# A change to a kernel

A Trainium2 kernel in raw Bass. Each change is traced through the code before it is run; then its result is given, and at the end why.

## The inputs

The reference program's inputs, by name, type and shape:

~~~text
x: float32 [12500, 32]
src: int32 [200000]
dst: int32 [200000]
edge_attr_10: float32 [200000, 10]
edge_attr_3: float32 [200000, 3]
edge_attr_32: float32 [200000, 32]
edge_weight: float32 [200000]
L0_gnn_W1: float32 [96, 64]
L0_gnn_b1: float32 [64]
L0_gnn_W2: float32 [64, 32]
L0_gnn_b2: float32 [32]
L1_gnn_attn_w: float32 [64]
L2_gnn_W1: float32 [10, 16]
L2_gnn_W2: float32 [16, 896]
L3_gnn_W1: float32 [32, 64]
L3_gnn_b1: float32 [64]
L3_gnn_W2: float32 [64, 32]
L3_gnn_b2: float32 [32]
~~~

## The kernel

This version passes the check below. Parts that the changes do not touch are left out, as marked.

~~~python
from contextlib import ExitStack
import numpy as np
import concourse.bass as bass
from concourse import mybir
P = 128
N, E, F = 12500, 200000, 32
NP_REAL = 125
NT = N // NP_REAL
NPAD = P * NT
JC = 56
NCH = 28
J = JC * NCH
EP = P * J
HALF = NCH // 2
G = 4
NG = JC // G
# ... lines 17 to 23 stand in the diff
BIG = 1.0e38
# ... lines 25 to 30 stand in the diff
ACT = mybir.ActivationFunctionType
AX = mybir.AxisListType
F32 = mybir.dt.float32
I32 = mybir.dt.int32
BF16 = mybir.dt.bfloat16
def after(eng, sem, value):
    if isinstance(value, int) and value <= 0:
        return
    eng.wait_ge(sem, value)
class Steps:
    def __init__(self, eng, sem, base=0):
        self.eng, self.sem, self.base, self.k = eng, sem, base, 0
    def done(self, ins):
        self.k += 1
        ins.then_inc(self.sem, 1)
# ... lines 46 to 48 left out
def graph_kernel(nc, d, out):
    with ExitStack() as ctx:
        def sb(name, shape, dt=F32):
            return ctx.enter_context(nc.sbuf_tensor(name, shape, dt))
        sems = {}
        def sem(name):
            if name not in sems:
                sems[name] = ctx.enter_context(nc.semaphore(name))
            return sems[name]
        def dram(name, shape, dt=F32):
            return nc.dram_tensor(name, shape, dt).ap()
        spread = dram("spread", (EP + NPAD, F))
        spread1 = dram("spread1", (EP + NPAD, 1))
        end_table = dram("end_table", (NPAD, 1), I32)
        table = {0: dram("table0", (NPAD, F)), 1: dram("table1", (NPAD, AW)),
                 2: dram("table2", (NPAD, F)), 3: dram("table3", (NPAD, F)),
                 4: dram("table4", (NPAD, F))}
        width = {0: F, 1: RW, 2: F, 3: F, 4: F}
# ... lines 67 to 74 stand in the diff
        fetched = sb("fetched", [P, NT * RW])
        att = sb("att", [P, NT * AW])
        zin = sb("zin", [P, 2, JC * ZW])
        zout = sb("zout", [P, 2, JC * RW])
        keep = sb("keep", [P, J])
        pen = sb("pen", [P, J])
        ea = sb("ea", [P, 6, J])
        dst0 = sb("dst0", [P, 1], I32)
        idx = sb("idx", [P, 2, JC], I32)
# ... lines 84 to 103 left out
        carry_in = sb("carry_in", [P, F])
# ... lines 105 to 108 left out
        before = once[:, 0:P]
# ... lines 110 to 114 left out
        w01 = sb("w01", [3 * F, 64])
# ... lines 116 to 118 left out
        aw = sb("aw", [P, 2 * F])
        w31 = sb("w31", [F, 64])
# ... lines 121 to 146 stand in the diff
            return zout[:, b, 0:JC * w].rearrange("p (j w) -> p j w", w=w)
        def orow_flat(b, w):
            return zout[:, b, 0:JC * w]
        def hold(eng, semaphore, value):
# ... lines 151 to 158 stand in the diff
                    step(0, b, b, s)
            with eng.Fori(1, HALF - 1) as i:
                for b in range(2):
                    for s in range(NG):
                        step(i, b, 2 * i + b, s)
            for b in range(2):
                for s in range(NG):
                    step(HALF - 1, b, NCH - 2 + b, s)
            for s in range(lags):
                step(HALF, 0, NCH, s)
        def behind(i, b, c, s, lag):
            if s >= lag:
                return None if isinstance(c, int) and c == NCH else (i, b, c, s - lag)
            if isinstance(c, int) and c == 0:
                return None
            return (i if b == 1 else i - 1, 1 - b, c - 1, s - lag + NG)
# ... lines 175 to 179 left out
                    body(i, b, 2 * i + b)
        def cols(c):
# ... lines 182 to 189 stand in the diff
                 for k in width}
        att3 = att[:, :].rearrange("p (t w) -> p t w", w=AW)
        scratch = att[:, 0:NT * F].rearrange("p (t w) -> p t w", w=F)
        dst_i, prev_i, next_i = (fetched[:, 0:J].bitcast(I32), fetched[:, J:2 * J].bitcast(I32),
                                 zout[:, :, :].rearrange("p b w -> p (b w)")[:, 0:J].bitcast(I32))
        block = ctx.enter_context(nc.Block())
        @block.sync
        def _(sp):
            for dst, src in ((dst_i, d["dst"][1:1 + EP]), (prev_i, d["dst"][0:EP]),
                             (next_i, d["dst"][2:2 + EP])):
                sp.dma_start(dst, src.rearrange("(p j) -> p j", j=J)).then_inc(sem("dst_loaded"), 16)
# ... lines 201 to 216 left out
            def store_table(k, tile):
                if k == 4:
                    sp.wait_ge(sem("out_copied3"), NT // G)
                else:
                    sp.wait_ge(sem("table_ready"), k + 1)
                sp.dma_start(table[k].rearrange("(p t) w -> p (t w)", t=NT), tile
                             ).then_inc(sem("table_stored"), 16)
            def load_idx(k, b, c):
                sp.dma_start(idx[:, b], d["src"][:, cols(c)]).then_inc(sem(f"idx_loaded{b}"), 16)
            def store_rows(k, i, b, c):
                hold(sp, sem("scanned"), NCH * k + c + 1)
# ... lines 228 to 236 left out
            def spread_rows(b, c):
                return spread[0:EP].rearrange("(p j) w -> p j w", j=J)[:, cols(c), :]
# ... lines 239 to 246 left out
                    sp.wait_ge(sem("spread"), 16 * NT * 1)
# ... lines 248 to 254 left out
                hold(sp, sem("score_copied"), c - 1)
# ... lines 256 to 268 left out
            sp.wait_ge(sem("spread"), 16 * NT * 2)
            sp.wait_ge(sem("table_ready"), 2)
# ... lines 271 to 274 left out
            def body1b(i, b, c):
                if isinstance(i, int) and b == 0:
                    sp.wait_ge(sem("score_copied"), NCH)
                hold(sp, sem("weighted"), c - 1)
# ... lines 279 to 283 left out
            store_rows(1, HALF - 1, 1, NCH - 1)
            sp.wait_ge(sem("scanned"), 2 * NCH)
# ... lines 286 to 302 stand in the diff
            chunks(sp, body2)
            store_rows(2, HALF - 1, 0, NCH - 2)
            store_rows(2, HALF - 1, 1, NCH - 1)
            for k in (3, 4):
                store_table(k, h[:, :, :].rearrange("p t f -> p (t f)"))
                def body3(i, b, c):
                    hold(sp, sem("scanned"), NCH * k + c - 1)
# ... lines 310 to 317 left out
        def _(pool):
            def take(dst, src, index):
                return pool.indirect_dma_start(out=dst, out_offset=None, in_=src,
                                               in_offset=bass.IndirectOffsetOnAxis(ap=index, axis=0))
# ... lines 322 to 333 stand in the diff
                w = width[k]
                for b in range(2):
                    pool.wait_ge(sem(f"stored{b}"), 16 * HALF * (k + 1))
                take(fix[:, 0:w], rows[k], fix_idx[:, 0:1]).then_inc(sem("fix_fetched"), 16)
# ... lines 338 to 340 left out
                for t in range(NT):
                    take(fetch[k][:, t, :], rows[k], end_idx[:, t:t + 1]).then_inc(sem("fetched"), 16)
            def spread_nodes(k, tile, where, first, w):
                pool.wait_ge(sem("table_ready"), k + 1)
                for t in range(NT):
                    put(where, start_idx[:, t:t + 1], tile(t)).then_inc(sem("spread"), 16)
                pool.wait_ge(sem("table_stored"), 16 * (k + 1))
                take(first, table[k], dst0[:, 0:1]).then_inc(sem("first"), 16)
            pool.wait_ge(sem("start_idx_ready"), 1)
            pool.wait_ge(sem("filled"), 16 * (1 + F + len(width)))
            pool.wait_ge(sem("end_table_stored"), 16)
# ... lines 352 to 369 stand in the diff
            def copy(dst, src):
                return act.activation(dst, src, ACT.Copy)
# ... lines 372 to 378 left out
            def body0(i, b, c):
                for s in range(NG + 2):
                    n = c * NG + s
# ... lines 382 to 388 stand in the diff
                        after(act, sem("out0"), m - 1)
                        act.activation(hid[0:64, g % 2, :], bank[2 + g % 2][0:64, :], ACT.Relu,
                                       bias=b01[:, 0:1]).then_inc(sem("relu0"), 1)
                    if s >= 2:
                        m, g = n - 2, s - 2
                        act.wait_ge(sem("out0"), m + 1)
                        if g == 0:
                            after(act, sem("scanned"), c - 1)
# ... lines 397 to 403 left out
            def body1(i, b, c):
                hold(act, sem(f"gathered1_{b}"), 16 * JC * (i + 1))
                copy(ea[:, 0, cols(c)], zrow(b, AW)[:, :, F]).then_inc(sem("score_copied"), 1)
# ... lines 407 to 412 left out
            def split_high(b, c, v):
# ... lines 414 to 425 stand in the diff
                v = s // 2 + 1
                return (b, c, v) if v < NV else (1 - b, c + 1, 0)
            def step2(i, b, c, s):
                nxt = next_split(i, b, c, s)
                if nxt and s % 2 == 0:
# ... lines 431 to 463 stand in the diff
                after(act, sem("hidden3"), g - 1)
                copy(tz[0:F, g % 2, 0:512], bank[g % 2][0:F, :]).then_inc(sem("transposed_copied3"), 1)
                act.wait_ge(sem("hidden3"), g + 1)
                after(act, sem("out3"), g - 1)
# ... lines 468 to 470 left out
        def _(pe):
            pe.wait_ge(sem("consts_loaded"), 16 * len(consts))
            def hist(i, b):
                hh = 2 * i + b
                pe.wait_ge(sem("hot"), hh + 1)
                for k in range(HC):
                    first = isinstance(i, int) and b == 0 and k == 0
                    ins = pe.matmul(bank[7][:, 0:NT], hot[:, b * HC + k, 0:P], hot[:, b * HC + k, P:P + NT],
# ... lines 479 to 493 left out
                pe.wait_ge(sem("scanned"), NCH * (k + 1))
# ... lines 495 to 497 left out
            def body0(i, b, c):
                for s in range(NG + 2):
                    n = c * NG + s
                    if s < NG:
                        if s == 0:
                            pe.wait_ge(sem(f"gathered0_{b}"), 16 * JC * (i + 1))
                            pe.wait_ge(sem(f"loaded0_{b}"), 32 * (i + 1))
                            pe.wait_ge(sem("spread_done0"), c + 1)
                        after(pe, sem("transposed_copied0"), n - 1)
                        for j in range(G):
                            ins = pe.transpose(bank[s % 2][0:ZW, j * P:(j + 1) * P],
                                               zrow(b, ZW)[:, s * G + j, :], ident[:, :])
                        ins.then_inc(sem("transposed0"), 1)
                    if 1 <= s <= NG:
# ... lines 512 to 518 stand in the diff
                        pe.wait_ge(sem("relu0"), m + 1)
                        after(pe, sem("out_copied0"), m - 1)
                        for j in range(G):
                            ins = pe.matmul(bank[4 + g % 2][:, j * F:(j + 1) * F],
                                            hid[0:64, g % 2, j * P:(j + 1) * P], w02[:, :],
                                            start=True, stop=True)
                        ins.then_inc(sem("out0"), 1)
            chunks(pe, body0)
            turn_carry(0)
            for m in range(2):
                pe.wait_ge(sem("max_end"), m + 1)
                pe.transpose(bank[0][0:1, 0:P], c1[:, :], ident[:, :]).then_inc(sem("max_turned"), 1)
# ... lines 531 to 556 stand in the diff
                    if s % 2 == 0:
                        pe.wait_ge(sem("split2"), c * NV + s // 2 + 1)
# ... lines 559 to 594 stand in the diff
                pe.wait_ge(sem("update3"), 1)
                after(pe, sem("transposed_copied3"), g - 1)
                for j in range(G):
                    ins = pe.transpose(bank[g % 2][0:F, j * P:(j + 1) * P], scratch[:, g * G + j, :], ident[:, :])
                ins.then_inc(sem("transposed3"), 1)
                pe.wait_ge(sem("transposed_copied3"), g + 1)
                after(pe, sem("relu3"), g - 1)
# ... lines 602 to 604 left out
                after(pe, sem("out_copied3"), g - 1)
                for j in range(G):
                    ins = pe.matmul(bank[4 + g % 2][:, j * F:(j + 1) * F], hid[0:64, g % 2, j * P:(j + 1) * P],
                                    w32[:, :], start=True, stop=True)
                ins.then_inc(sem("out3"), 1)
            turn_carry(4)
        @block.vector
        def _(dve):
            order = [0]
            def link(ins):
                order[0] += 1
                ins.then_inc(sem("dve_order"), 1)
                dve.wait_ge(sem("dve_order"), order[0])
            def mark(ins, name, value=1):
                ins.then_inc(sem(name), 1)
                dve.wait_ge(sem(name), value)
# ... lines 621 to 625 left out
            scan = dve.tensor_tensor_scan
# ... lines 627 to 647 left out
            mark(ts(fix[:, 0:RW], kcols[:, :], -1.0, BIG, ALU.add, ALU.mult), "marks_ready", 2)
            mark(ts(c3[:, :], c3[:, :], -1.0, BIG, ALU.add, ALU.mult), "marks_ready", 3)
# ... lines 650 to 660 stand in the diff
                for k in range(HC):
                    col = (hh * HC + k)
                    at = slice(col, col + 1) if isinstance(col, int) else bass.ds(col, 1)
                    ts(hot[:, b * HC + k, 0:P], iota_b[:, :], ea[:, 1, at], None, ALU.is_equal)
                    ins = ts(hot[:, b * HC + k, P:P + NT], iota_b[:, 0:NT], ea[:, 2, at], None, ALU.is_equal)
                ins.then_inc(sem("hot"), 1)
# ... lines 667 to 671 left out
            dve.wait_ge(sem("hot_used"), J // HC)
# ... lines 673 to 686 left out
            mark(tt(start_idx[:, :], n1[:, :], dump_n[:, :], ALU.add), "start_idx_ready")
            dve.wait_ge(sem("marks_turned"), 3)
# ... lines 689 to 700 stand in the diff
                link(ts(c2[:, :], c1[:, :], plimit[:, 0:1], None, ALU.is_lt))
                link(tt(c2[:, :], c2[:, :], keep[:, 0:1], ALU.mult))
# ... lines 703 to 729 left out
            def segment_part(k, w, b, c, marks, op0, op1, src, part):
                o = orow(b, w)
                if k == 2 and part == 0:
                    dve.wait_ge(sem("combined2"), c + 1)
                for f in range(part * (w // 2), w if part else w // 2):
                    ins = scan(o[:, :, f], marks[:, cols(c)], src[:, :, f], carry[:, f:f + 1], op0, op1)
                if part == 1:
                    ins.then_inc(sem("scan_steps"), 1)
                    dve.wait_ge(sem("scan_steps"), NCH * k + c + 1)
                    dve.tensor_copy(carry[:, 0:w], o[:, JC - 1, :]).then_inc(sem("scanned"), 1)
                    dve.wait_ge(sem("scanned"), NCH * k + c + 1)
            def spread_rows(k, i, b, c, z):
# ... lines 742 to 758 stand in the diff
                    body(i, 0, c - 1)
                elif not isinstance(i, int):
# ... lines 761 to 766 left out
            def max0(i, b, c):
                dve.wait_ge(sem("out_copied0"), NG * (c + 1))
# ... lines 769 to 787 left out
            mark(dve.tensor_reduce(att3[:, :, F + 1], temp, AX.X, ALU.add), "table_ready", 2)
            dve.wait_ge(sem("score_copied"), NCH)
            dve.wait_ge(sem("spread1_loaded"), 16)
            dve.wait_ge(sem("first"), 32)
# ... lines 792 to 845 left out
            link(tt(ea[:, 2], vec[:, :, 2], ea[:, 5], ALU.mult))
# ... lines 847 to 853 stand in the diff
            def combine2(i, b, c, part):
# ... lines 855 to 861 stand in the diff
                    for k in range(3):
                        ins = tt(v[:, :, 8 * k:8 * k + 8], e[:, :, 16:24], unit(k, c, 8), ALU.mult)
                    ins.then_inc(sem("combine_steps2"), 1)
# ... lines 865 to 867 left out
                else:
                    dve.wait_ge(sem("combine_steps2"), 2 * c + 2)
                    for k in range(3):
                        tt(o[:, :, 8 + k:F:3], v[:, :, 8 * k:8 * k + 8], e[:, :, 8:16], ALU.mult)
# ... lines 872 to 920 stand in the diff
                if 9 <= s < 12 and not last:
# ... lines 922 to 928 left out
            for part in range(4):
                spread_part(2, 0, 0, 0, zrow(0, ZW), part)
            for part in range(3):
# ... lines 932 to 938 stand in the diff
                segment_part(2, F, 1, NCH - 1, keep, ALU.mult, ALU.add, orow(1, F), part)
# ... lines 940 to 946 left out
            def convolve(k):
                link(dve.memset(carry[:, :], 0.0))
                def body(i, b, c):
                    dve.wait_ge(sem(f"gathered{k}_{b}"), 16 * JC * (i + 1))
# ... lines 951 to 970 left out
def kernel(**inputs):
# ... lines 972 to 977 left out
    arrays = {
# ... lines 979 to 987 left out
        "b02": np.tile(a["L0_gnn_b2"].reshape(1, F), (P, 1)),
        "aw": np.tile(a["L1_gnn_attn_w"].reshape(1, 2 * F), (P, 1)),
# ... lines 990 to 1014 stand in the diff
    arrays["dump_n"] = (EP + np.arange(NPAD)).astype(np.float32).reshape(P, NT)
    arrays["plimit"] = ((r + 1) * J).astype(np.float32)[:, None]
    arrays["iota"] = np.tile(r.astype(np.float32)[None], (P, 1))
    arrays = {k: np.ascontiguousarray(v) for k, v in arrays.items()}
# ... lines 1019 to 1025 left out
~~~

## The check

Each version is built for the chip and then run in the instruction-level simulator with its race detector on. The run must end, and the outputs must be finite and agree with the reference within bounds. A version can fail by a data race, a semaphore race, a deadlock, NaN or inf, wrong values, a read of memory that it has not written, or a refusal by the build. The simulator fills memory that was never written with NaN and refuses most reads of bytes that still belong to an earlier tile. The race detector takes semaphore waits and drains, with what follows from them, as order. Queue order serves between TensorE's matmuls and transposes, except in the row-tile case below; on another engine it does not order a compute instruction's write after an earlier compute instruction's read, whatever the distance. It also counts as data races, when nothing orders them, two engines on one PSUM bank and 32-partition quadrant, reads included; two matmuls from different row tiles of one tiling mode into one bank and quadrant; and two Pool instructions in which different Q7 cores both read or both write the same 16 partitions, the cores being counted from each operand's start partition. A wait on an engine's compute instruction covers its earlier compute instructions. Most reads of SBUF or PSUM bytes last written under another tensor's name are refused, padding included.

## Change 1, to the kernel above

~~~diff
--- before.py
+++ after.py
@@ -17,7 +17,11 @@
 V = 2 * G
 NV = JC // V
 ZW = 96
+ZQ, ZS, ZV, ZA = 8, 24, 56, 80
 ZE = 90
+NA = 3 * P
+NB = 3 * P + 16
+WN = NA + 2 * NB
 AW = 34
 RW = 33
 HC = 14
@@ -25,6 +29,7 @@
 EPS = 1e-5
 TANH_GAIN = 1.593
 PW_S, PW_V = 0.17677669529663687, 0.25
+W121 = 1.5 ** 0.5
 ALPHA = 2.0 ** 0.5 / 10.0 ** 0.5 / 4.0
 LEAKY = 0.01
 ALU = mybir.AluOpType
@@ -67,8 +72,8 @@
         rows = {k: dram(f"rows{k}", (EP + P, width[k])) for k in width}
         stash = dram("stash", (EP, AW))
         x = sb("x", [P, NT, F])
-        prod_f = sb("prod", [P, 2 * 7 * 512])
-        prod = prod_f[:, :].rearrange("p (b a e) -> p b a e", b=2, a=7)
+        prod_f = sb("prod", [P, NT * F + J + 2 * P + NT])
+        prod = prod_f[:, 0:4 * 768].rearrange("p (b w) -> p b w", b=4)
         h = prod_f[:, 0:NT * F].rearrange("p (t f) -> p t f", f=F)
         zero = prod_f[:, NT * F:NT * F + J]
         hot = prod_f[:, 0:HC * (P + NT)].bitcast(BF16).rearrange("p (k w) -> p k w", w=P + NT)
@@ -121,26 +126,28 @@
         w32 = sb("w32", [64, F])
         b31 = sb("b31", [64, 1])
         b32 = sb("b32", [P, F])
-        w1_parts = sb("w1_parts", [ZW, 3, P], BF16)
-        sel = sb("sel", [ZW, 10, P], BF16)
+        wz = [sb(f"wz{q}", [P, WN], BF16) for q in range(2)]
         ident_b = sb("ident_b", [P, P], BF16)
-        wa = sb("wa", [P, 4, 24])
-        wd = sb("wd", [16, P])
-        we = sb("we", [16, P])
-        sumw = sb("sumw", [P, 8])
-        tz = sb("tz", [ZW, 2, 768])
+        tz = sb("tz", [P, 2, 768])
         hid = sb("hid", [P, 2, 512])
-        dw = sb("dw", [P, 2, 512])
+        dst_rows = sb("dst_rows", [P, JC * F])
         qtemp = sb("qtemp", [P, 2 * JC * 16])
-        tz_b = tz[:, :, :].rearrange("p b w -> p (b w)").bitcast(BF16).rearrange("p (b w) -> p b w", b=2)
-        parts = ea[:, 4:6, :].rearrange("p a j -> p (a j)")[:, 0:2 * V * 144].bitcast(BF16).rearrange(
-            "p (b j s k f) -> p b j s k f", b=2, j=V, s=3, k=3)
-        rest = pen[:, 0:V * ZW].rearrange("p (j s f) -> p j s f", j=V, s=3)
-        sel_f = prod_f[0:ZW, 0:10 * P].rearrange("p (a m) -> p a m", a=10)
-        w1_f = prod_f[0:ZW, 10 * P:11 * P]
-        w1_r = prod_f[0:ZW, 11 * P:12 * P]
+        tz_b = tz[:, :, :].rearrange("p b w -> p (b w)").bitcast(BF16).rearrange(
+            "p (b j s e) -> p b j s e", b=2, j=G, s=3)
+        parts = ea[:, 4:6, :].rearrange("p a j -> p (a j)")[:, 0:2 * V * 192].bitcast(BF16).rearrange(
+            "p (b j k f) -> p b j k f", b=2, j=3 * V, k=4)
+        rest = pen[:, 0:V * ZW].rearrange("p (j f) -> p j f", f=32)
+        w_f, w_sub = prod_f[:, 0:WN], prod_f[:, WN:WN + 2 * NB]
+        w_rest = prod_f[:, WN + 2 * NB:2 * WN + 2 * NB]
+        w121 = prod_f[:, 2 * WN + 2 * NB:2 * WN + 2 * NB + 1]
         eo = [t[:, 0:JC * 48].rearrange("p (j w) -> p j w", w=48) for t in (att, fetched)]
-        bank = [ctx.enter_context(nc.psum_tensor(f"bank{i}", [P, 512], F32)) for i in range(8)]
+        psum = ctx.enter_context(nc.psum_tensor("psum", [P, 8 * 512], F32))
+        bank = [psum[:, 512 * i:512 * (i + 1)] for i in range(8)]
+        y = psum[:, :].rearrange("p (j a w) -> p j a w", j=G, a=2)
+        turned01 = psum[:, :].bitcast(BF16).rearrange("p (j a w) -> p j a w", j=G, a=2)[
+            :, :, 0, 2 * NA:2 * NA + 2 * P]
+        turned2 = psum[:, :].bitcast(BF16).rearrange("p (j a w) -> p j a w", j=G, a=2)[
+            :, :, 1, 2 * NB:2 * NB + P]
         def zrow(b, w):
             return zin[:, b, 0:JC * w].rearrange("p (j w) -> p j w", w=w)
         def orow(b, w):
@@ -151,8 +158,6 @@
             after(eng, semaphore, value)
             if not isinstance(value, int):
                 eng.sem_inc(sem("gate"))
-        def block_bank(b, g, a):
-            return 3 + (7 * (b * NG + g) + a) % 4
         def steps(eng, step, lags):
             for b in range(2):
                 for s in range(NG):
@@ -182,8 +187,7 @@
             return slice(c * JC, (c + 1) * JC) if isinstance(c, int) else bass.ds(c * JC, JC)
         consts = [(w01[:, :], d["w01"]), (w02[:, :], d["w02"]), (b01[:, :], d["b01"]), (b02[:, :], d["b02"]),
                   (aw[:, :], d["aw"]), (w31[:, :], d["w31"]), (w32[:, :], d["w32"]), (b31[:, :], d["b31"]),
-                  (b32[:, :], d["b32"]), (w1_f, d["w1rep"]), (sel_f, d["sel"]),
-                  (wa[:, :, :], d["wa"]), (wd[:, :], d["wd"]), (we[:, :], d["we"]), (sumw[:, :], d["sumw"]),
+                  (b32[:, :], d["b32"]), (w_f, d["w_f"]), (w_sub, d["w_sub"]), (w121, d["w121"]),
                   (ident[:, :], d["ident"]), (before, d["before"]), (dump[:, :], d["dump"]), (dump_n, d["dump_n"]),
                   (plimit[:, :], d["plimit"]), (iota_f, d["iota"])]
         fetch = {k: fetched[:, 0:NT * width[k]].rearrange("p (t w) -> p t w", w=width[k])
@@ -286,17 +290,18 @@
             sp.dma_start(zin[:, :, :].rearrange("p b w -> p (b w)")[:, 0:3 * J],
                          d["a3"].rearrange("(p j) w -> p (j w)", j=J)).then_inc(sem("vec_loaded"), 16)
             sp.dma_start(ea[:, 3], d["wgt"].rearrange("(p j) -> p j", j=J)).then_inc(sem("vec_loaded"), 16)
-            store_table(2, h[:, :, :].rearrange("p t f -> p (t f)"))
+            store_table(2, att[:, 0:NT * F])
             sp.wait_ge(sem("vec_read"), 1)
             def body2(i, b, c):
+                hold(sp, sem("spread_done2"), c)
+                if isinstance(i, int) and b == 0:
+                    sp.wait_ge(sem("spread"), 16 * NT * 3)
+                sp.dma_start(dst_rows[:, :].rearrange("p (j w) -> p j w", w=F), spread_rows(b, c)
+                             ).then_inc(sem("dst_rows_loaded"), 16)
                 hold(sp, sem("split2"), NV * (c - 1))
                 load_idx(2, b, c)
-                sp.dma_start(zrow(b, ZW)[:, :, 80:90],
+                sp.dma_start(zrow(b, ZW)[:, :, ZA:ZE],
                              d["a10"].rearrange("(p j) w -> p j w", j=J)[:, cols(c), :]
-                             ).then_inc(sem(f"loaded2_{b}"), 16)
-                if isinstance(i, int) and b == 0:
-                    sp.wait_ge(sem("spread"), 16 * NT * 3)
-                sp.dma_start(zrow(b, ZW)[:, :, F:2 * F], spread_rows(b, c)
                              ).then_inc(sem(f"loaded2_{b}"), 16)
                 if not isinstance(i, int):
                     store_rows(2, i - 1, b, c - 2)
@@ -322,12 +327,12 @@
             def put(dst, index, src):
                 return pool.indirect_dma_start(out=dst, out_offset=bass.IndirectOffsetOnAxis(ap=index, axis=0),
                                                in_=src, in_offset=None)
-            def gather(k, w, row_width, used, also=None):
+            def gather(k, w, row_width, first=0):
                 pool.wait_ge(sem("table_stored"), 16 * (k + 1))
                 def body(i, b, c):
                     hold(pool, sem(f"idx_loaded{b}"), 16 * (HALF * k + i + 1))
                     for j in range(JC):
-                        take(zrow(b, row_width)[:, j, 0:w], table[k], idx[:, b, j:j + 1]
+                        take(zrow(b, row_width)[:, j, first:first + w], table[k], idx[:, b, j:j + 1]
                              ).then_inc(sem(f"gathered{k}_{b}"), 16)
                 chunks(pool, body)
             def fix_and_fetch(k):
@@ -352,18 +357,18 @@
             pool.wait_ge(sem("dst0_ready"), 1)
             take(fix_end[:, :], end_table, dst0[:, 0:1]).then_inc(sem("fix_end_fetched"), 16)
             spread_nodes(0, lambda t: h[:, t, :], spread, carry_in[:, :], F)
-            gather(0, F, ZW, "input_used0")
+            gather(0, F, ZW)
             pool.wait_ge(sem("fix_idx_ready"), 1)
             fix_and_fetch(0)
             spread_nodes(1, lambda t: att3[:, t, F + 1:F + 2], spread1, fix[:, 0:AW], 1)
-            gather(1, AW, AW, "score_copied")
+            gather(1, AW, AW)
             fix_and_fetch(1)
-            spread_nodes(2, lambda t: h[:, t, :], spread, carry_in[:, :], F)
+            spread_nodes(2, lambda t: scratch[:, t, :], spread, carry_in[:, :], F)
             pool.wait_ge(sem("vec_read"), 1)
-            gather(2, F, ZW, "input_used2")
+            gather(2, F, ZW, ZS)
             fix_and_fetch(2)
             for k in (3, 4):
-                gather(k, F, F, f"scanned{k}")
+                gather(k, F, F)
                 fix_and_fetch(k)
         @block.scalar
         def _(act):
@@ -382,7 +387,7 @@
                     if s < NG:
                         act.wait_ge(sem("transposed0"), n + 1)
                         after(act, sem("hidden0"), n - 1)
-                        copy(tz[:, s % 2, 0:512], bank[s % 2][0:ZW, :]).then_inc(sem("transposed_copied0"), 1)
+                        copy(tz[0:ZW, s % 2, 0:512], bank[s % 2][0:ZW, :]).then_inc(sem("transposed_copied0"), 1)
                     if 1 <= s <= NG:
                         m, g = n - 1, s - 1
                         act.wait_ge(sem("hidden0"), m + 1)
@@ -414,12 +419,12 @@
                 if v == 0:
                     act.wait_ge(sem("ready2"), c + 1)
                 after(act, sem("transposed2"), 2 * (c * NV + v) - 2)
-                copy(parts[:, (b + v) % 2, :, :, 0, :],
-                     zrow(b, ZW)[:, v * V:(v + 1) * V, :].rearrange("p j (s f) -> p j s f", s=3)
-                     ).then_inc(sem("split_high"), 1)
+                z = zrow(b, ZW)[:, v * V:(v + 1) * V, :].rearrange("p j (s f) -> p (j s) f", s=3)
+                copy(parts[:, (b + v) % 2, :, 0:4:3, :],
+                     z.unsqueeze(2).broadcast_to([P, 3 * V, 2, 32])).then_inc(sem("split_high"), 1)
             def split_mid(b, c, v):
                 act.wait_ge(sem("split_rest"), c * NV + v + 1)
-                copy(parts[:, (b + v) % 2, :, :, 1, :], rest).then_inc(sem("split_mid"), 1)
+                copy(parts[:, (b + v) % 2, :, 1, :], rest).then_inc(sem("split_mid"), 1)
             def next_split(i, b, c, s):
                 if isinstance(c, int) and (c == NCH or (c == NCH - 1 and s >= NG - 2)):
                     return None
@@ -431,33 +436,27 @@
                     split_high(*nxt)
                 elif nxt:
                     split_mid(*nxt)
+                if behind(i, b, c, s, 0):
+                    n = c * NG + s
+                    act.wait_ge(sem("transposed2"), n + 1)
+                    after(act, sem("column2"), G * (n - 1))
+                    copy(tz_b[:, s % 2, :, 0:2, :].rearrange("p j s e -> p j (s e)"), turned01)
+                    copy(tz_b[:, s % 2, :, 2, :], turned2).then_inc(sem("transposed_copied2"), 1)
                 if at := behind(i, b, c, s, 1):
                     _, _, cc, g = at
-                    m = cc * NG + g
-                    act.wait_ge(sem("hidden2"), m + 1)
-                    after(act, sem("product2"), 7 * (m - 1))
-                    act.activation(hid[:, g % 2, :], bank[2][:, :], ACT.Relu).then_inc(sem("relu2"), 1)
-                    act.wait_ge(sem("dw2"), m + 1)
-                    copy(dw[:, g % 2, :], bank[2][:, :]).then_inc(sem("dw_copied2"), 1)
-                if at := behind(i, b, c, s, 0):
-                    n = c * NG + s
-                    act.wait_ge(sem("transposed2"), n + 1)
-                    after(act, sem("block2"), 7 * (n - 1))
-                    copy(tz_b[:, s % 2, 0:1024], bank[0][0:ZW, :].bitcast(BF16))
-                    copy(tz_b[:, s % 2, 1024:1536], bank[1][0:ZW, 0:256].bitcast(BF16)
-                         ).then_inc(sem("transposed_copied2"), 1)
-                if at := behind(i, b, c, s, 3):
-                    _, bb, cc, g = at
-                    act.wait_ge(sem("out2"), cc * NG + g + 1)
-                    if g == 0:
-                        after(act, sem("combined2"), cc - 1)
-                    o = bank[7][:, 0:G * 48].rearrange("p (j w) -> p j w", w=48)
-                    e = eo[bb][:, g * G:(g + 1) * G]
-                    act.activation(e[:, :, 0:16], o[:, :, 0:16], ACT.Tanh)
-                    copy(e[:, :, 16:48], o[:, :, 16:48]).then_inc(sem("out_copied2"), 1)
+                    for j in range(G):
+                        act.wait_ge(sem("hidden2"), G * (cc * NG + g) + j + 1)
+                        act.activation(hid[:, 0, 16 * j:16 * (j + 1)], y[:, j, 1, 3 * P:NB], ACT.Relu
+                                       ).then_inc(sem("relu2"), 1)
+                if s == 2 and not (isinstance(c, int) and c in (0, NCH)):
+                    tanh2(1 - b, c - 1)
+            def tanh2(b, c):
+                act.wait_ge(sem("summed2"), JC // 2 * (c + 1))
+                act.activation(eo[b][:, :, 0:16], eo[b][:, :, 0:16], ACT.Tanh).then_inc(sem("tanh2"), 1)
             split_high(0, 0, 0)
             split_mid(0, 0, 0)
-            steps(act, step2, 3)
+            steps(act, step2, 1)
+            tanh2(1, NCH - 1)
             root(3)
             for g in range(NT // G):
                 act.wait_ge(sem("transposed3"), g + 1)
@@ -512,7 +511,7 @@
                         m, g = n - 1, s - 1
                         pe.wait_ge(sem("transposed_copied0"), m + 1)
                         after(pe, sem("relu0"), m - 1)
-                        pe.matmul(bank[2 + g % 2][0:64, :], w01[:, :], tz[:, g % 2, 0:512],
+                        pe.matmul(bank[2 + g % 2][0:64, :], w01[:, :], tz[0:ZW, g % 2, 0:512],
                                   start=True, stop=True).then_inc(sem("hidden0"), 1)
                     if s >= 2:
                         m, g = n - 2, s - 2
@@ -531,26 +530,6 @@
                 pe.wait_ge(sem("max_scanned"), m + 1)
                 pe.transpose(bank[1][:, 0:1], rowc[0:1, :], ident[0:1, 0:1]).then_inc(sem("max_turned"), 1)
             turn_carry(1)
-            feeds = (((0, 0),), ((1, 1),), ((2, 2),), ((3, 2),),
-                     ((4, 0), (5, 1)), ((6, 0), (7, 1)), ((8, 0), (9, 1)))
-            def block(m, b, g, a):
-                after(pe, sem("product2"), 7 * m + a - 3)
-                for q, (which, part) in enumerate(feeds[a]):
-                    ins = pe.matmul(bank[block_bank(b, g, a)][:, :], sel[:, which, :],
-                                    tz_b[:, g % 2, part * 512:(part + 1) * 512],
-                                    start=(q == 0), stop=(q == len(feeds[a]) - 1))
-                ins.then_inc(sem("block2"), 1)
-            def hidden(m, g):
-                pe.wait_ge(sem("transposed_copied2"), m + 1)
-                after(pe, sem("dw_copied2"), m)
-                for q in range(3):
-                    ins = pe.matmul(bank[2][:, :], w1_parts[:, q, :], tz_b[:, g % 2, 1024:1536],
-                                    start=(q == 0), stop=(q == 2))
-                ins.then_inc(sem("hidden2"), 1)
-            def weights(m, g):
-                pe.wait_ge(sem("relu2"), m + 1)
-                pe.matmul(bank[2][:, :], wd[:, :], hid[0:16, g % 2, :], start=True, stop=True
-                          ).then_inc(sem("dw2"), 1)
             def step2(i, b, c, s):
                 if behind(i, b, c, s, 0):
                     n = c * NG + s
@@ -559,36 +538,29 @@
                     after(pe, sem("transposed_copied2"), n)
                     for j in range(G):
                         for q in range(3):
-                            to = bank[q // 2][0:ZW, :].bitcast(BF16)[:, (q % 2) * 512 + j * P:(q % 2) * 512 + (j + 1) * P]
-                            ins = pe.transpose(to, parts[:, (b + s // 2) % 2, (s % 2) * G + j, q].rearrange(
+                            to = turned01[:, j, q * P:(q + 1) * P] if q < 2 else turned2[:, j]
+                            ins = pe.transpose(to, parts[:, (b + s // 2) % 2, 3 * ((s % 2) * G + j) + q].rearrange(
                                 "p k f -> p (k f)"), ident_b[:, :])
                     ins.then_inc(sem("transposed2"), 1)
-                at1, at2, at3 = (behind(i, b, c, s, lag) for lag in (1, 2, 3))
-                m1 = at1 and at1[2] * NG + at1[3]
-                m2 = at2 and at2[2] * NG + at2[3]
-                for a in range(7):
-                    if a == 1 and at1:
-                        hidden(m1, at1[3])
-                    if a == 4 and at1:
-                        weights(m1, at1[3])
-                    if at2:
-                        block(m2, at2[1], at2[3], a)
-                if at3:
-                    _, _, cc, g = at3
+                if at := behind(i, b, c, s, 1):
+                    _, _, cc, g = at
                     m = cc * NG + g
-                    pe.wait_ge(sem("product2"), 7 * m + 7)
-                    after(pe, sem("out_copied2"), m)
+                    pe.wait_ge(sem("transposed_copied2"), m + 1)
                     for j in range(G):
-                        e = slice(j * P, (j + 1) * P)
-                        for a in range(4):
-                            pe.matmul(bank[7][:, j * 48:j * 48 + 24], prod[:, g % 2, a, e],
-                                      wa[:, a, :], start=(a == 0), stop=(a == 3))
-                        for q in range(3):
-                            ins = pe.matmul(bank[7][:, j * 48 + 24 + 8 * q:j * 48 + 32 + 8 * q],
-                                            prod[:, g % 2, 4 + q, e], sumw[:, :], start=True, stop=True)
-                    ins.then_inc(sem("out2"), 1)
+                        after(pe, sem("product2"), G * (m - 1) + j + 1)
+                        rows_ = [tz_b[:, g % 2, j, q] for q in range(3)]
+                        for r in range(2):
+                            for q in range(2):
+                                ins = pe.matmul(y[:, j, 1, 0:NB], rows_[1 + r],
+                                                wz[q][:, NA + r * NB:NA + (r + 1) * NB],
+                                                start=(r == 0 and q == 0), stop=(r == 1 and q == 1))
+                        ins.then_inc(sem("hidden2"), 1)
+                        for q in range(2):
+                            ins = pe.matmul(y[:, j, 0, 0:NA], rows_[0], wz[q][:, 0:NA],
+                                            start=(q == 0), stop=(q == 1))
+                        ins.then_inc(sem("column2"), 1)
             pe.wait_ge(sem("weights2_ready"), 1)
-            steps(pe, step2, 3)
+            steps(pe, step2, 1)
             turn_carry(2)
             turn_carry(3)
             for g in range(NT // G):
@@ -650,11 +622,19 @@
             dve.wait_ge(sem("consts_loaded"), 16 * len(consts))
             link(dve.tensor_copy(iota_b[:, :], iota_f[:, :]))
             link(dve.tensor_copy(ident_b[:, :], ident[:, :]))
-            link(dve.tensor_copy(sel[:, :, :], sel_f))
-            link(dve.tensor_copy(w1_parts[:, 0, :], w1_f))
-            link(tt(w1_r, w1_f, w1_parts[:, 0, :], ALU.subtract))
-            link(dve.tensor_copy(w1_parts[:, 1, :], w1_r))
-            link(tt(w1_parts[:, 2, :], w1_r, w1_parts[:, 1, :], ALU.subtract))
+            link(ts(w_f[:, 0:2 * P], w_f[:, 0:2 * P], ALPHA * PW_S, None, ALU.mult))
+            link(ts(w_f[:, 2 * P:NA], w_f[:, 2 * P:NA], ALPHA * PW_V, None, ALU.mult))
+            link(ts(w_f[:, 2 * P:NA], w_f[:, 2 * P:NA], w121, None, ALU.mult))
+            link(ts(w_sub, w_sub, -ALPHA * PW_V * W121 / 3.0, None, ALU.mult))
+            for r in range(2):
+                v = w_f[:, NA + r * NB:NA + r * NB + 3 * P]
+                link(stt(v, v, ALPHA * PW_V / 3.0 ** 0.5, w_sub[:, r * NB:r * NB + 3 * P], ALU.mult, ALU.add))
+            link(dve.tensor_copy(wz[0][:, :], w_f))
+            link(tt(w_rest, w_f, wz[0][:, :], ALU.subtract))
+            link(dve.tensor_copy(wz[1][:, :], w_rest))
+            link(tt(w_rest, w_rest, wz[1][:, :], ALU.subtract))
+            link(dve.tensor_copy(wz[0][ZW:P, :], w_rest[ZW:P, :]))
+            mark(dve.memset(wz[1][ZW:P, :], 0.0), "weights2_ready")
             def hist(i, b):
                 hh = 2 * i + b
                 after(dve, sem("hot_used"), hh - 1)
@@ -689,12 +669,6 @@
             link(dve.tensor_copy(krow[:, :], bank[0][0:RW, 0:P]))
             link(dve.tensor_copy(penkrow[:, :], bank[1][0:RW, 0:P]))
             link(dve.tensor_copy(bkrow[:, :], bank[2][0:1, 0:P]))
-            link(ts(wa[:, :, 0:16], wa[:, :, 0:16], ALPHA * PW_S, None, ALU.mult))
-            link(ts(wa[:, 0:2, 16:24], wa[:, 0:2, 16:24], ALPHA * PW_V, None, ALU.mult))
-            link(ts(wa[:, 2:4, 16:24], wa[:, 2:4, 16:24], ALPHA * PW_V * 1.5 ** 0.5, None, ALU.mult))
-            link(ts(we[:, :], we[:, :], -ALPHA * PW_V * 1.5 ** 0.5 / 3.0, None, ALU.mult))
-            mark(stt(wd[:, :], wd[:, :], ALPHA * PW_V / 3.0 ** 0.5, we[:, :], ALU.mult, ALU.add),
-                 "weights2_ready")
             def fix_index():
                 dve.wait_ge(sem("fix_end_fetched"), 16)
                 link(dve.tensor_copy(c1[:, :], fix_end[:, :]))
@@ -742,17 +716,28 @@
                 for part in range(4):
                     spread_part(k, i, b, c, z, part)
             def spread_part(k, i, b, c, z, part):
+                src = dst_rows[:, :].rearrange("p (j w) -> p j w", w=F) if k == 2 else z[:, :, F:2 * F]
+                to = (lambda f: f if f < 8 else ZV - 8 + f) if k == 2 else (lambda f: F + f)
                 if part == 0:
                     if isinstance(c, int) and c == 0:
                         dve.wait_ge(sem("first"), 16 * (k + 1))
-                    dve.wait_ge(sem(f"loaded{k}_{b}"), 32 * (i + 1))
+                    if k == 2:
+                        dve.wait_ge(sem("dst_rows_loaded"), 16 * (c + 1))
+                        after(dve, sem("split2"), NV * (c - 1))
+                    else:
+                        dve.wait_ge(sem(f"loaded{k}_{b}"), 32 * (i + 1))
                 for f in range(8 * part, 8 * part + 8):
-                    ins = scan(z[:, :, F + f], keep[:, cols(c)], z[:, :, F + f], carry_in[:, f:f + 1],
+                    ins = scan(z[:, :, to(f)], keep[:, cols(c)], src[:, :, f], carry_in[:, f:f + 1],
                                ALU.mult, ALU.add)
                 if part == 3:
                     ins.then_inc(sem(f"spread_steps{k}"), 1)
                     dve.wait_ge(sem(f"spread_steps{k}"), c + 1)
-                    dve.tensor_copy(carry_in[:, :], z[:, JC - 1, F:2 * F]).then_inc(sem(f"spread_done{k}"), 1)
+                    if k == 2:
+                        dve.tensor_copy(carry_in[:, 0:8], z[:, JC - 1, 0:8])
+                        last = dve.tensor_copy(carry_in[:, 8:F], z[:, JC - 1, ZV:ZA])
+                    else:
+                        last = dve.tensor_copy(carry_in[:, :], z[:, JC - 1, F:2 * F])
+                    last.then_inc(sem(f"spread_done{k}"), 1)
                     dve.wait_ge(sem(f"spread_done{k}"), c + 1)
             def before_chunk(i, b, c, body):
                 if b == 1:
@@ -847,7 +832,9 @@
             link(dve.memset(zrow(0, ZW)[:, :, ZE:ZW], 0.0))
             mark(dve.memset(zrow(1, ZW)[:, :, ZE:ZW], 0.0), "vec_read")
             norm_relu(2)
-            mark(ts(h[:, :, :], h[:, :, :], 0.0, None, ALU.max), "table_ready", 3)
+            link(ts(scratch[:, :, 0:8], h[:, :, 0:8], 0.0, None, ALU.max))
+            mark(ts(scratch[:, :, 8:F].rearrange("p t (k u) -> p t k u", k=3),
+                    h[:, :, 8:F].rearrange("p t (u k) -> p t k u", k=3), 0.0, None, ALU.max), "table_ready", 3)
             link(dve.memset(carry[:, :], 0.0))
             def unit(k, c, n):
                 return ea[:, k, cols(c)].unsqueeze(2).broadcast_to([P, JC, n])
@@ -855,7 +842,7 @@
                 e, o = eo[b], orow(b, F)
                 v = qtemp[:, 0:JC * 24].rearrange("p (j w) -> p j w", w=24)
                 if part == 0:
-                    dve.wait_ge(sem("out_copied2"), NG * (c + 1))
+                    dve.wait_ge(sem("tanh2"), c + 1)
                     if not (isinstance(c, int) and c < 2):
                         dve.wait_ge(sem(f"stored{b}"), 16 * (HALF * 2 + i))
                     tt(e[:, :, 0:16], e[:, :, 0:16], unit(3, c, 16), ALU.mult)
@@ -872,49 +859,62 @@
                     ts(o[:, :, 0:8], e[:, :, 0:8], 1.0, None, ALU.mult).then_inc(sem("combined2"), 1)
             def project(i, b, c, part):
                 z = zrow(b, ZW)
-                q = [qtemp[:, m * JC * 16:(m + 1) * JC * 16].rearrange("p (j w) -> p j w", w=16) for m in range(2)]
+                q = z[:, :, ZQ:ZS].rearrange("p j (h u) -> p j h u", h=2)
+                temp = [qtemp[:, m * JC * 16:(m + 1) * JC * 16].rearrange("p (j h u) -> p j h u", h=2, u=8)
+                        for m in range(2)]
                 if part == 0:
                     dve.wait_ge(sem(f"gathered2_{b}"), 16 * JC * (i + 1))
-                    for half in range(2):
-                        for k in range(3):
-                            dst = z[:, :, 64:80] if k == 0 else q[k - 1]
-                            ins = tt(dst[:, :, 8 * half:8 * half + 8], z[:, :, F * half + 8 + k:F * half + F:3],
-                                     unit(k, c, 8), ALU.mult)
+                    dve.wait_ge(sem(f"loaded2_{b}"), 16 * (i + 1))
+                    for k in range(3):
+                        both = z[:, :, ZS + 8 * (k + 1):ZS + 8 * (k + 1) + 48].rearrange(
+                            "p j (h w) -> p j h w", h=2)[:, :, :, 0:8]
+                        ins = tt((q, *temp)[k], both,
+                                 ea[:, k, cols(c)].unsqueeze(2).unsqueeze(3).broadcast_to([P, JC, 2, 8]), ALU.mult)
                     ins.then_inc(sem("q_steps2"), 1)
                 elif part == 1:
                     dve.wait_ge(sem("q_steps2"), 2 * c + 1)
-                    tt(z[:, :, 64:80], z[:, :, 64:80], q[0], ALU.add).then_inc(sem("q_steps2"), 1)
+                    tt(q, q, temp[0], ALU.add).then_inc(sem("q_steps2"), 1)
                 else:
                     dve.wait_ge(sem("q_steps2"), 2 * c + 2)
-                    tt(z[:, :, 64:80], z[:, :, 64:80], q[1], ALU.add).then_inc(sem("ready2"), 1)
+                    tt(q, q, temp[1], ALU.add).then_inc(sem("ready2"), 1)
             def split_rest(b, c, v):
                 after(dve, sem("split2"), c * NV + v)
                 dve.wait_ge(sem("split_high"), c * NV + v + 1)
-                tt(rest, zrow(b, ZW)[:, v * V:(v + 1) * V, :].rearrange("p j (s f) -> p j s f", s=3),
-                   parts[:, (b + v) % 2, :, :, 0, :], ALU.subtract).then_inc(sem("split_rest"), 1)
+                tt(rest, zrow(b, ZW)[:, v * V:(v + 1) * V, :].rearrange("p j (s f) -> p (j s) f", s=3),
+                   parts[:, (b + v) % 2, :, 0, :], ALU.subtract).then_inc(sem("split_rest"), 1)
             def split_low(b, c, v):
                 dve.wait_ge(sem("split_mid"), c * NV + v + 1)
-                tt(parts[:, (b + v) % 2, :, :, 2, :], rest, parts[:, (b + v) % 2, :, :, 1, :],
+                tt(parts[:, (b + v) % 2, :, 2, :], rest, parts[:, (b + v) % 2, :, 1, :],
                    ALU.subtract).then_inc(sem("split2"), 1)
+            def product(n, j):
+                dve.wait_ge(sem("column2"), n + 1)
+                dve.wait_ge(sem("relu2"), n + 1)
+                tt(prod[:, j].rearrange("p (a o k) -> p a o k", a=2, k=16),
+                   y[:, j, :, 0:NA].rearrange("p a (o k) -> p a o k", k=16),
+                   hid[:, 0, 16 * j:16 * (j + 1)].unsqueeze(1).unsqueeze(1).broadcast_to([P, 2, 24, 16]), ALU.mult
+                   ).then_inc(sem("product2"), 1)
+            def sum_pair(n, b, g, q):
+                dve.wait_ge(sem("product2"), n)
+                dve.tensor_reduce(eo[b][:, G * g + 2 * q:G * g + 2 * q + 2, :].rearrange("p j w -> p (j w)"),
+                                  prod[:, 2 * q:2 * q + 2].rearrange("p j (o k) -> p (j o) k", k=16),
+                                  AX.X, ALU.add).then_inc(sem("summed2"), 1)
             def step2(i, b, c, s):
                 last = isinstance(c, int) and c >= NCH - 1
-                at = behind(i, b, c, s, 2)
-                for a in range(7):
-                    if at:
-                        _, bb, cc, g = at
-                        n = cc * NG + g
-                        if a == 0:
-                            dve.wait_ge(sem("relu2"), n + 1)
-                            after(dve, sem("out2"), n - 1)
-                        if a == 4:
-                            dve.wait_ge(sem("dw_copied2"), n + 1)
-                        dve.wait_ge(sem("block2"), 7 * n + a + 1)
-                        tt(prod[:, g % 2, a, :], bank[block_bank(bb, g, a)][:, :],
-                           (hid if a < 4 else dw)[:, g % 2, :], ALU.mult).then_inc(sem("product2"), 1)
-                    if a == 3 and not (isinstance(c, int) and (c == NCH or (c == NCH - 1 and s >= NG - 2))):
-                        v = s // 2 + 1
-                        nxt = (b, c, v) if v < NV else (1 - b, c + 1, 0)
-                        (split_rest if s % 2 == 0 else split_low)(*nxt)
+                if at := behind(i, b, c, s, 1):
+                    _, bb, cc, g = at
+                    for q in range(2):
+                        n = G * (cc * NG + g) + 2 * q
+                        after(dve, sem("summed2"), n // 2 - 1 if isinstance(n, int) else
+                              2 * (cc * NG + g) + q - 1)
+                        product(n, 2 * q)
+                        if not (isinstance(cc, int) and cc == 0 and g == 0 and q == 0):
+                            pg = (bb, g, 0) if q else ((bb, g - 1, 1) if g else (1 - bb, NG - 1, 1))
+                            sum_pair(n, *pg)
+                        product(n + 1, 2 * q + 1)
+                if not (isinstance(c, int) and (c == NCH or (c == NCH - 1 and s >= NG - 2))):
+                    v = s // 2 + 1
+                    nxt = (b, c, v) if v < NV else (1 - b, c + 1, 0)
+                    (split_rest if s % 2 == 0 else split_low)(*nxt)
                 nb, ni = 1 - b, (i if b == 0 else i + 1)
                 if not last and s < 4:
                     spread_part(2, ni, nb, c + 1, zrow(nb, ZW), s)
@@ -932,7 +932,8 @@
                 project(0, 0, 0, part)
             split_rest(0, 0, 0)
             split_low(0, 0, 0)
-            steps(dve, step2, 3)
+            steps(dve, step2, 1)
+            sum_pair(J, 1, NG - 1, 1)
             for part in range(3):
                 combine2(HALF - 1, 1, NCH - 1, part)
             for part in range(2):
@@ -990,25 +991,28 @@
         "w31": a["L3_gnn_W1"], "w32": a["L3_gnn_W2"], "b31": a["L3_gnn_b1"].reshape(64, 1),
         "b32": np.tile(a["L3_gnn_b2"].reshape(1, F), (P, 1)),
     }
-    w1rep = np.zeros((3, 32, P), np.float32)
-    w1rep[:, 16:26] = np.tile(a["L2_gnn_W1"], (1, 8))
-    arrays["w1rep"] = w1rep.reshape(ZW, P)
-    w2 = a["L2_gnn_W2"].reshape(16, 7, 16, 8)
-    rows_of = lambda path, half: w2[:, path, 8 * half:8 * half + 8].transpose(1, 0, 2).reshape(P, 8)
-    arrays["wa"] = np.stack([np.concatenate([rows_of(path, half) for path in paths], axis=1)
-                             for paths in ((0, 2, 4), (1, 3, 6)) for half in range(2)], axis=1)
-    arrays["wd"] = w2[:, 5].reshape(16, P)
-    arrays["we"] = w2[:, 6].reshape(16, P)
-    sel = np.zeros((3, 32, 10, P), np.float32)
-    for m in range(P):
-        u, w = m // 16, m // 8
-        for blk, col in enumerate((u, u, u, 8 + u)):
-            sel[:, col, blk, m] = 1.0
+    w2 = a["L2_gnn_W2"].reshape(16, 7, 16, 8).transpose(1, 2, 3, 0)
+    set0 = np.zeros((32, 3, 8, 16), np.float32)
+    s_of = (slice(24, 32), slice(0, 8))
+    for half in range(2):
+        u = slice(8 * half, 8 * half + 8)
+        set0[s_of[half]] = w2[(0, 2, 4), u].transpose(1, 0, 2, 3)
+        set0[8 + 8 * half:16 + 8 * half] = w2[(1, 3, 6), u].transpose(1, 0, 2, 3)
+    def vector_sets(path, hidden):
+        sets = np.zeros((2, 32, NB), np.float32)
         for k in range(3):
-            sel[:, 8 + 3 * (w % 8) + k, 4 + 2 * k + (w >= 8), m] = 1.0
-    arrays["sel"] = sel.reshape(ZW, 10, P)
+            o = slice(k * P, (k + 1) * P)
+            sets[0, 8 * k:8 * k + 8, o] = w2[path, 0:8].reshape(8, P)
+            to = sets[0, 24:32] if k == 0 else sets[1, 8 * (k - 1):8 * k]
+            to[:, o] = w2[path, 8:16].reshape(8, P)
+        if hidden:
+            sets[1, 16:26, 3 * P:] = a["L2_gnn_W1"]
+        return np.concatenate(list(sets), axis=1)
+    arrays["w_f"] = np.tile(np.concatenate([set0.reshape(32, NA), vector_sets(5, True)], axis=1), (4, 1))
+    arrays["w_sub"] = np.tile(vector_sets(6, False), (4, 1))
+    rows32 = np.arange(P) % 32
+    arrays["w121"] = np.where((rows32 >= 8) & (rows32 < 24), W121, 1.0).astype(np.float32)[:, None]
     r = np.arange(P)
-    arrays["sumw"] = (r[:, None] % 8 == np.arange(8)[None]).astype(np.float32)
     arrays["ident"] = np.eye(P, dtype=np.float32)
     arrays["before"] = (r[:, None] < r[None]).astype(np.float32)
     arrays["dump"] = (EP + r).astype(np.float32)[:, None]
~~~

### Trace

1. The diff, hunk by hunk.
 - Constants: ZQ/ZS/ZV/ZA = 8/24/56/80, NA = 384, NB = 400, WN = 1184, W121.
 - Buffers: `prod_f` resized, `prod` becomes 4 slots of 768. `wz`, `dst_rows` are new. `tz` has 128 rows, `parts` has k = 4. One `psum` tensor carries `bank`, `y`, `turned01`, `turned2`.
 - `block_bank` is removed and `consts` is altered.
 - SP: table 2 is stored from `att`; `body2` loads `dst_rows` and only `a10` into `zin`.
 - Pool: `gather` takes an offset, layer 2 goes to column 24.
 - ACT: `split_high` writes k = 0 and 3. `step2` copies turned rows from all banks, then does four relus. `tanh2` is new.
 - PE: transposes go to `turned01`/`turned2`, matmuls to `y`; lag is 1.
 - DVE: weight preparation, spread, project, `product`, `sum_pair`.
 - Host: new weight arrays.

2. PSUM map. `y` is "(j a w)" with j = 4, a = 2, w = 512 fp32, so `y[:, j, a]` is bank 2j + a. `turned01` takes bf16 columns 768 to 1023 of bank 2j, bytes 1536 to 2047; `y[:, j, 0, 0:NA]` takes bytes 0 to 1535. `turned2` takes bytes 1600 to 1855 of bank 2j + 1; `y[:, j, 1, 0:NB]` takes bytes 0 to 1599. No bytes overlap, and each matmul stays in one bank. All eight banks, however, now hold both kinds of data, and every access covers all four quadrants.

3. Do the `start=True` matmuls destroy turned rows waiting in the same bank? The Trainium skill's PSUM page states that `first_mm` clears has_written bits of the whole bank and not the data. The transposes never accumulate, and each two-matmul or four-matmul group runs with no transpose between its members. Values survive.

4. PE against ACT in layer 2, by hand.
 PE step n: `after(pe, sem("transposed_copied2"), n)`, twelve transposes, `transposed2` to n + 1. Then for m = n - 1: `pe.wait_ge(sem("transposed_copied2"), m + 1)`, that is n, the copy of step n - 1. Then the matmuls into banks 2j + 1 and 2j.
 ACT step n: `act.wait_ge(sem("transposed2"), n + 1)`, `after(act, sem("column2"), G * (n - 1))`, then the two copies that read `turned01` (banks 0, 2, 4, 6) and `turned2` (banks 1, 3, 5, 7).

 Step n = 1: PE transposes 1 after copied >= 1. For m = 0 the wait is copied >= 1, already met, and `after(pe, sem("product2"), G * (m - 1) + j + 1)` asks for -3 to 0, so nothing is waited for. PE writes banks 1, 0, 3, 2, 5, 4, 7, 6. ACT at n = 1 waits for transposed2 >= 2 and column2 >= 0, the latter empty. It therefore reads banks 0 to 7 once the transposes are complete, which is exactly when PE goes on to the matmuls.

5. Does anything else order these two? For PE to follow ACT copy 1, it would need transposed_copied2 >= 2; the next such wait is at step 2, after the matmuls of m = 0. For ACT to follow the matmuls, it would need column2 >= 4; at n = 1 it asks for 0. The ACT instructions before the copy are `split_mid` at odd s, tied to `split_rest` from DVE. DVE step 1 begins with `product(0, 0)`, which waits for column2 and for `relu2`, and ACT relu 0 comes after copy 1. The `split_rest` that step 1's `split_mid` needs is issued in DVE step 0, before any product. So no path exists in either direction.

6. A middle trip, n = 10. The matmuls of m = 9 wait for copied >= 10 and product2 >= 33 to 36, the products of m = 8. ACT copy 10 waits for transposed2 >= 11 and column2 >= 36, covering m = 0 to 8. Matmuls 9 and copy 10 are again unordered on all eight banks. At the last step, c = NCH, s = 0, no transpose or copy runs, so only that trip is clean. The old layout kept transposes in banks 0 and 1 with the hidden, block and output matmuls in banks 2 to 7, so the lag was harmless there.

7. Is the same bank at different columns enough? The PSUM page says a different address in one bank and quadrant still collides, PE write against ACT read included. The check counts that pair as a data race as well.

8. PE transposes against DVE products. At even s, PE waits for `split2`, whose `split_low` is issued in the preceding DVE step after the products of m = n - 2; that closes even n. At odd n = 3, transposes 3 wait only for copied >= 3, ACT copy 2, and that copy precedes the relus of m = 1 on ACT. Products of m = 1 read banks 0 to 7 in DVE step 2 and nothing makes PE wait for them. A second conflict of the same sort stands.

9. The `hid` slot: relu (m, j) waits for hidden2, whose matmuls waited for product (m - 1, j). The overwrite is ordered. `prod` reuse is held by `summed2`: product pair n/2 asks for n/2 - 1 sums, which covers the pair two back in the same slots.

10. Could a deadlock come first? DVE step n needs relu m = n - 1, which needs ACT copy n, which needs transposes n, which need a split made in DVE step n - 1 or earlier. `tanh2` for c - 1 at s = 2 needs 28c sums; the last is issued in DVE step s = 1 of chunk c, between `product(n, 0)` and `product(n + 1, 1)`. No cycle is found.

11. Build legality. `product` uses three free dims on each operand with only `y` in PSUM. `tensor_reduce` reads [P, 96, 16] and writes 96. `wz[0][ZW:P, :]` starts at partition 96. Weight scratch needs 2 * 1184 + 800 + 1 = 3169 of 5124 columns. PSUM is 16 KiB per partition exactly. Project reads columns 32 to 79, filled by gather (24 to 55) and spread (56 to 79). Nothing is refused here. The full SBUF total cannot be formed.

12. Ranking. The conflict of steps 4 to 7 has no ordering path on any schedule and is met at n = 1, the first overlapped group of layer 2; step 8 follows at n = 3. Values might well come out right, since bytes are disjoint. The forecast is a data race on a PSUM bank between the PE matmuls of one group and the ACT copy of the next group's turned rows.

Verdict before the run: it fails with a data race (chance of passing: 5 in 100).

### Result

The version failed with a data race.

~~~text
PsumBankConflict: PSUM bank conflict (core 0): Activation READ(psum) and the earlier PE WRITE(psum) both use PSUM bank 0, partitions 0-31, and nothing orders them: the earlier instruction is PE instruction #5138 and engine Activation is only synchronized with PE instructions through #5132.
Prior Instruction I-9840 :  PE Matmult out=[dt.float32@psum_set:[[4096, 128], [1, 384]]] in=[dt.bfloat16@wz1_set:[[1184, 128], [1, 384]], dt.bfloat16@tz_set:[[3072, 128], [1, 128]]] start_tensor_calc=False stop_tensor_calc=True tile_size=(128, 128) tile_position=(0, 0)  update:S[column2]++1
Current Instruction I-7042 : ACT Activation wait:S[transposed2]>=2 out=[dt.bfloat16@tz_set+1536:[[3072, 128], [384, 4], [1, 256]]] in=[dt.bfloat16@psum_set+768:[[8192, 128], [2048, 4], [1, 256]], 0, 1, 0] func=ActivationFunctionType.Copy 
~~~

## Trying a fix

Steps 4 to 8 found it: PE #5138, the bank 0 `column2` matmul, follows the transposes through #5132 by six matmuls, while ACT I-7042 waits only for `transposed2` >= 2. Step 8's products need ordering too. PE must wait for copy n before matmuls, and for old products before transposes.

~~~diff
--- before.py
+++ after.py
@@ -537,4 +537,5 @@
                         pe.wait_ge(sem("split2"), c * NV + s // 2 + 1)
                     after(pe, sem("transposed_copied2"), n)
+                    after(pe, sem("product2"), G * (n - 1))
                     for j in range(G):
                         for q in range(3):
@@ -543,4 +544,5 @@
                                 "p k f -> p (k f)"), ident_b[:, :])
                     ins.then_inc(sem("transposed2"), 1)
+                    pe.wait_ge(sem("transposed_copied2"), n + 1)
                 if at := behind(i, b, c, s, 1):
                     _, _, cc, g = at
~~~

Copy n now precedes matmuls n - 1, and products n - 2, which follow their relus, precede transposes n. That also orders copy n after those products. The last trip has no copy and gets no new wait. Deadlock looks excluded: copy n needs matmuls only through n - 2, and the products needed belong to DVE step n - 1. Left-out layer code and a hidden value error remain the main risks. Chance of passing: 82 in 100.

The patched version passed the check.

The run confirms that both waits together satisfy the check, on banks and values; it was not run on a chip. Neither wait was tested alone, so the `product2` wait for step 8's conflict is not proven by itself. The word "must" in the try is too strong for the first pair: an ACT wait for the matmuls of m = n - 1 before copy n would order it as well, and that was not tried. This is a cure: real order is added and the shared layout stays. Given up are the overlaps of copy n with matmuls n - 1, and of transposes n with products n - 2 at odd n. That #5132 is the last transpose is likely, not stated by the message.

## Why change 1 failed

The rule comes from the stated check and the Trainium skill's PSUM page: accesses by two engines to one bank and quadrant need an order between them, whatever the columns.

In the starting kernel the matmuls also ran one to three groups behind the transposes. Between them and the copies of turned rows this was safe, because the transposes used banks 0 and 1 and the matmuls used 2 to 7.

A chip is exposed too: the page reports `PSUM_COLLISION` and wrong data for a ScalarE read overlapping a TensorE write.

The trace in hindsight. Steps 4 and 5 decided it, and both hold.

Step 6 is false in "so only that trip is clean". Trip n = 0 has no matmul, and copy 0 is ordered before the matmuls of m = 0, so it is clean too.

Step 8's second conflict, odd-n transposes against DVE products, holds in the printed code but was not reported. The patched version closes it with the `product2` wait before the transposes. That wait also covers the relus, since each product follows its relu.

Step 11 left the SBUF total open. The failing version reached simulation, so space was not refused.

To carry over. When a change packs pipeline stages into unused columns of shared PSUM banks, list per bank and quadrant which engines touch it at each lag, and find an order, direct or through other waits, between every cross-engine pair that shares both. Disjoint bytes do not separate them.
